# Finer start-up loads: first x blocks and first adjacency tile split in two, with the opening layer-norm work interleaved into the first sub-tiles

A Trainium2 kernel in raw Bass, reviewed for correctness before it was run.

## The reference

~~~python
import numpy as np
import jax
import jax.numpy as jnp
def _softmax(x, axis=-1):
    return jax.nn.softmax(x, axis=axis)
def _gelu(x):
    return jax.nn.gelu(x, approximate=True)
def _silu(x):
    return jax.nn.silu(x)
def _sigmoid(x):
    return jax.nn.sigmoid(x)
def _layernorm(x, axis=-1, eps=1e-05):
    m = jnp.mean(x, axis=axis, keepdims=True)
    v = jnp.var(x, axis=axis, keepdims=True)
    return (x - m) / jnp.sqrt(v + eps)
def _scatter_add(tgt, idx, src, axis=0):
    return tgt.at[idx].add(src)
def _segment_sum(src, seg, n):
    return jax.ops.segment_sum(src, seg, n)
kernel_name = 'mk_adj_preln_d4_adj_r2_2ba728'
def setup_inputs(seed: int=0):
    np.random.seed(seed)
    _w = jnp.asarray
    def _rec_inputs():
        import jax
        import jax.numpy as jnp
        _gk = jax.random.key(seed)
        x = -0.0005207 + 1.001 * jax.random.normal(jax.random.fold_in(_gk, 1), (4096, 128), jnp.float32)
        _a = jax.random.bernoulli(jax.random.fold_in(_gk, 2), 0.00390625, (4096, 4096))
        _a = jnp.logical_or(_a, jnp.eye(4096, dtype=bool))
        _af = _a.astype(jnp.float32)
        _af = _af * jax.random.uniform(jax.random.fold_in(_gk, 3), (4096, 4096), jnp.float32, 0.05, 1)
        adj = _af
        return (x, adj)
    x, adj = _rec_inputs()
    def _L0_gnn_setup():
        import jax, jax.numpy as jnp
        import numpy as np
        N = 8192
        IN_DIM = 128
        OUT_DIM = 128
        def _message(X, A, W):
            deg = jnp.sum(A, axis=1, keepdims=True)
            A_norm = A / jnp.where(deg > 0, deg, 1.0)
            return A_norm @ X @ W
        key = jax.random.key(seed)
        k1, k2, k3, k4 = jax.random.split(key, 4)
        X = jax.random.normal(k1, (N, IN_DIM), dtype=jnp.float32)
        A = jax.random.uniform(k2, (N, N), dtype=jnp.float32)
        W_in = jax.random.normal(k3, (IN_DIM, OUT_DIM), dtype=jnp.float32) / np.sqrt(IN_DIM)
        W_out = jax.random.normal(k4, (IN_DIM, OUT_DIM), dtype=jnp.float32) / np.sqrt(IN_DIM)
        return {'X': X, 'A': A, 'W_in': W_in, 'W_out': W_out}
    _L0_gnn_all = _L0_gnn_setup()
    _L0_gnn_in = {k: v for k, v in _L0_gnn_all.items() if k in ('W_in', 'W_out')}
    del _L0_gnn_all
    def _L1_gnn_setup():
        import jax, jax.numpy as jnp
        import numpy as np
        N = 8192
        U = 128
        AVG_DEGREE = 32
        key = jax.random.key(seed)
        kx, ka, kw = jax.random.split(key, 3)
        x = jax.random.normal(kx, (N, U), dtype=jnp.float32)
        adj = (jax.random.uniform(ka, (N, N)) < AVG_DEGREE / N).astype(jnp.float32)
        W = jax.random.normal(kw, (U, U), dtype=jnp.float32) * 0.05
        b = jnp.zeros((U,), dtype=jnp.float32)
        return {'x': x, 'adj': adj, 'W': W, 'b': b}
    _L1_gnn_all = _L1_gnn_setup()
    _L1_gnn_in = {k: v for k, v in _L1_gnn_all.items() if k in ('W', 'b')}
    del _L1_gnn_all
    def _L2_gnn_setup():
        import jax, jax.numpy as jnp
        import numpy as np
        N = 4096
        F = 128
        U = 128
        EDGE_P = 0.002
        def adj_norm(adj):
            a_hat = adj + jnp.eye(adj.shape[0], dtype=adj.dtype)
            d_inv_sqrt = jax.lax.rsqrt(jnp.sum(a_hat, axis=-1))
            return a_hat * d_inv_sqrt[:, None] * d_inv_sqrt[None, :]
        key = jax.random.key(seed)
        k1, k2, k3 = jax.random.split(key, 3)
        a = (jax.random.uniform(k1, (N, N)) < EDGE_P).astype(jnp.float32)
        adj = jnp.maximum(a, a.T)
        x = jax.random.normal(k2, (N, F), dtype=jnp.float32)
        W = jax.random.normal(k3, (F, U), dtype=jnp.float32) * 0.05
        b = jnp.zeros((U,), dtype=jnp.float32)
        return {'x': x, 'adj': adj, 'W': W, 'b': b}
    _L2_gnn_all = _L2_gnn_setup()
    _L2_gnn_in = {k: v for k, v in _L2_gnn_all.items() if k in ('W', 'b')}
    del _L2_gnn_all
    def _L3_gnn_setup():
        import jax, jax.numpy as jnp
        import numpy as np
        N = 8192
        C = 128
        F = 128
        key = jax.random.key(seed)
        k1, k2, k3, k4 = jax.random.split(key, 4)
        X = jax.random.normal(k1, (N, C), dtype=jnp.float32)
        adj = jax.random.uniform(k2, (N, N), dtype=jnp.float32)
        W = jax.random.normal(k3, (C, F), dtype=jnp.float32) * 0.05
        b = jax.random.normal(k4, (F,), dtype=jnp.float32) * 0.05
        return {'X': X, 'adj': adj, 'W': W, 'b': b}
    _L3_gnn_all = _L3_gnn_setup()
    _L3_gnn_in = {k: v for k, v in _L3_gnn_all.items() if k in ('W', 'b')}
    del _L3_gnn_all
    return {'x': x, 'adj': adj, 'L0_gnn_W_in': _L0_gnn_in['W_in'], 'L0_gnn_W_out': _L0_gnn_in['W_out'], 'L1_gnn_W': _L1_gnn_in['W'], 'L1_gnn_b': _L1_gnn_in['b'], 'L2_gnn_W': _L2_gnn_in['W'], 'L2_gnn_b': _L2_gnn_in['b'], 'L3_gnn_W': _L3_gnn_in['W'], 'L3_gnn_b': _L3_gnn_in['b']}
def reference(x, adj, L0_gnn_W_in, L0_gnn_W_out, L1_gnn_W, L1_gnn_b, L2_gnn_W, L2_gnn_b, L3_gnn_W, L3_gnn_b):
    import jax
    import jax.numpy as jnp
    def _L0_gnn_ref(X, A, W_in, W_out):
        import jax, jax.numpy as jnp
        import numpy as np
        N = 8192
        IN_DIM = 128
        OUT_DIM = 128
        def _message(X, A, W):
            deg = jnp.sum(A, axis=1, keepdims=True)
            A_norm = A / jnp.where(deg > 0, deg, 1.0)
            return A_norm @ X @ W
        X_in = _message(X, A, W_in)
        X_out = _message(X, A.T, W_out)
        return X_in + X_out
    def _L1_gnn_ref(x, adj, W, b):
        import jax, jax.numpy as jnp
        import numpy as np
        N = 8192
        U = 128
        AVG_DEGREE = 32
        adj = jax.lax.stop_gradient(adj)
        neigh1 = adj @ x
        x1 = jax.nn.swish(neigh1 @ W + b)
        neigh2 = adj @ x1
        x2 = jax.nn.swish(neigh2 @ W + b)
        return x2
    def _L2_gnn_ref(x, adj, W, b):
        import jax, jax.numpy as jnp
        import numpy as np
        N = 4096
        F = 128
        U = 128
        EDGE_P = 0.002
        def adj_norm(adj):
            a_hat = adj + jnp.eye(adj.shape[0], dtype=adj.dtype)
            d_inv_sqrt = jax.lax.rsqrt(jnp.sum(a_hat, axis=-1))
            return a_hat * d_inv_sqrt[:, None] * d_inv_sqrt[None, :]
        adj_n = adj_norm(adj)
        h = adj_n @ x
        h = h @ W + b
        return jax.nn.relu(h)
    def _L3_gnn_ref(X, adj, W, b):
        import jax, jax.numpy as jnp
        import numpy as np
        N = 8192
        C = 128
        F = 128
        adj_hat = adj + jnp.eye(adj.shape[0], dtype=adj.dtype)
        d_inv_sqrt = 1.0 / jnp.sqrt(jnp.sum(adj_hat, axis=1))
        adj_norm = adj_hat * d_inv_sqrt[:, None] * d_inv_sqrt[None, :]
        out = adj_norm @ (X @ W) + b
        return jax.nn.relu(out)
    h = jnp.maximum(_layernorm(x, axis=-1), 0.0)
    x = x + _L0_gnn_ref(h, adj, L0_gnn_W_in, L0_gnn_W_out)
    h = jnp.maximum(_layernorm(x, axis=-1), 0.0)
    x = x + _L1_gnn_ref(h, adj, L1_gnn_W, L1_gnn_b)
    h = jnp.maximum(_layernorm(x, axis=-1), 0.0)
    x = x + _L2_gnn_ref(h, adj, L2_gnn_W, L2_gnn_b)
    h = jnp.maximum(_layernorm(x, axis=-1), 0.0)
    x = x + _L3_gnn_ref(h, adj, L3_gnn_W, L3_gnn_b)
    return x
_drawn_inputs = setup_inputs
def setup_inputs(seed=0):
    import zlib
    import numpy as np
    out = dict(_drawn_inputs(seed))
    spreads = {'L1_gnn_b': (0.0, 0.1), 'L2_gnn_b': (0.0, 0.531)}
    factors = {'L3_gnn_b': 7.403}
    for name, (base, spread) in spreads.items():
        noise = np.random.default_rng([zlib.crc32(name.encode()), seed]).standard_normal(out[name].shape)
        drawn = base * np.exp(spread * noise) if base else spread * noise
        out[name] = jnp.asarray(drawn.astype(out[name].dtype))
    for name, factor in factors.items():
        out[name] = (out[name] * factor).astype(out[name].dtype)
    return out
~~~

## The kernel before

This version passed the check below.

~~~python
from contextlib import ExitStack
import concourse.bass as bass
from concourse import mybir
F32 = mybir.dt.float32
F32R = mybir.dt.float32r
ALU = mybir.AluOpType
ACT = mybir.ActivationFunctionType
AX_X = mybir.AxisListType.X
P = 128
EPS = 1e-5
def build_gnn_stack(nc, x, adj, adj_t, w_in, w_out, w1, b1, w2, b2, w3, b3, out):
    NB, D = x.shape[1], x.shape[2]
    assert D == P and NB == 32
    GB = 4
    GW = GB * P
    CB = 2 * GB
    CW = CB * P
    NG = NB // CB
    NQ = NB // GB
    NS = NB
    UNITS = NG * NG
    US = 2 * CB
    SWEEPS = 4
    RING = 8
    S0 = UNITS * US
    ctx = ExitStack()
    with ctx:
        def sb(name, shape, dt=F32):
            return ctx.enter_context(nc.sbuf_tensor(name, shape, dt))
        def sem(name):
            return ctx.enter_context(nc.semaphore(name))
        x_sb = sb("x_sb", [P, NB, D])
        h_hi = [sb(f"h_hi{i}", [P, NB, D], F32R) for i in range(2)]
        h_lo = [sb(f"h_lo{i}", [P, NB, D], F32R) for i in range(2)]
        raw = sb("raw", [P, 4, 2 * CW])
        a_hi = sb("a_hi", [P, RING, CW], F32R)
        a_lo = sb("a_lo", [P, RING, CW], F32R)
        acc = sb("acc", [P, NB * P])
        prod_t = sb("prod_t", [P, 2, GW])
        w_sb = sb("w_sb", [P, 5, D])
        b_sb = sb("b_sb", [P, 3, D])
        ident = sb("ident", [P, P])
        ident_r = sb("ident_r", [P, P], F32R)
        row_part = sb("row_part", [P, NB, NG])
        col_part = sb("col_part", [P, NB, NG])
        deg = sb("deg", [P, 4, CB])
        deg_sum = sb("deg_sum", [P, NB])
        inv = sb("inv", [P, 2, CB])
        d_isqrt = sb("d_isqrt", [P, NB])
        zt = sb("zt", [P, GW])
        act_raw = sb("act_raw", [P, GW])
        stats = sb("stats", [P, GB, 6])
        mv = sb("mv", [P, GB, 2])
        std = sb("std", [P, GB])
        rstd = sb("rstd", [P, GB])
        lnscale = sb("lnscale", [P, GB])
        lnbias = sb("lnbias", [P, GB])
        table_warm = sb("table_warm", [P, 1])
        eps_sb = sb("eps_sb", [P, 1])
        minus_half = sb("minus_half", [P, 1])
        newton = sb("newton", [P, 3, GB])
        banks = [ctx.enter_context(nc.psum_tensor(f"bank{i}", [P, GW], F32)) for i in range(8)]
        out_ps = (banks[0:2], banks[2:4])
        col_ps = banks[4:6]
        z_ps = banks[6:8]
        stats0 = zt[:, 0:6 * NB].rearrange("p (b s) -> p b s", s=6)
        mv0 = zt[:, 256:256 + 2 * NB].rearrange("p (b s) -> p b s", s=2)
        std0, rstd0, bias0 = (zt[:, 384 + i * NB:384 + (i + 1) * NB] for i in range(3))
        x_in = [sem(f"x_in{i}") for i in range(NG)]
        const_in = sem("const_in")
        ident_made = sem("ident_made")
        eps_made = sem("eps_made")
        tile_in = [sem(f"tile_in{i}") for i in range(4)]
        stats0_ready = sem("stats0_ready")
        mv0_ready = sem("mv0_ready")
        std0_ready = sem("std0_ready")
        rstd0_ready = sem("rstd0_ready")
        bias0_ready = sem("bias0_ready")
        sub_hi = sem("sub_hi")
        sub_lo = sem("sub_lo")
        sub_used = sem("sub_used")
        acc_ready = sem("acc_ready")
        prod_ready = sem("prod_ready")
        z_ready = sem("z_ready")
        z_free = sem("z_free")
        zt_ready = sem("zt_ready")
        silu_ready = sem("silu_ready")
        x_upd = sem("x_upd")
        stats_ready = sem("stats_ready")
        mv_ready = sem("mv_ready")
        std_ready = sem("std_ready")
        rstd_ready = sem("rstd_ready")
        newton_done = sem("newton_done")
        lnscale_ready = sem("lnscale_ready")
        lnbias_ready = sem("lnbias_ready")
        act_ready = sem("act_ready")
        h_hi_ready = sem("h_hi_ready")
        h_ready = sem("h_ready")
        deg_step = sem("deg_step")
        dsq_ready = sem("dsq_ready")
        out_done = sem("out_done")
        def n_of0(u, s):
            return u * US + s
        def n_of(sweep, g, s):
            return S0 + ((sweep - 1) * NG + g) * NS + s
        tiles = []
        for u in range(UNITS):
            c, g = u // NG, u % NG
            tiles += [(adj_t, g, c * GB + t) for t in range(GB)] + [(adj, c, g * GB + t) for t in range(GB)]
        for sweep in range(1, SWEEPS + 1):
            tiles += [(adj_t, g, t) for g in range(NG) for t in range(NB // 2)]
        def sub_raw(n):
            return raw[:, n // 2 % 4, n % 2 * CW:(n % 2 + 1) * CW]
        def sub(t, n):
            return t[:, n % RING, :]
        def split_n(sweep, q):
            return (sweep + 1) * NQ + q
        LN_BEFORE = {0: 0, 2: NQ, 3: 2 * NQ}
        SET_OF = {-1: 0, 0: 1, 1: 0, 2: 1, 3: 0}
        W_OF = {1: 2, 2: 2, 3: 3, 4: 4}
        B_OF = {1: 0, 2: 0, 3: 1, 4: 2}
        def z_col(c, half):
            return 2 * c + half if c < NG - 1 else 14 + half
        def z_row(g, half):
            return 6 + 2 * g + half
        def z_of(sweep, q):
            return 16 + (sweep - 1) * NQ + q
        def prod_col(c, half):
            return 2 * c + half
        def prod_of(sweep, q):
            return 2 * NG + (sweep - 1) * NQ + q
        LATER = 8
        AT_PROD, AT_WEIGHTS = (3, 4), (1, 3)
        AT_Z = 5
        AT_SILU = {1: 8, 2: 7}
        AT_STATS = 8
        AT_AFFINE = 11
        AT_HI = {1: 8, 2: 13, 3: 13}
        AT_LO = {1: 9, 2: 14, 3: 14}
        AT_OWN = 20
        COL_PROD, COL_WEIGHTS, COL_DEG, COL_ADD = (3, 4), (1, 3), 2, (5, 7)
        ROW_ACC, ROW_WEIGHTS, ROW_DEG, ROW_ADD = (11, 13), (1, 3), 2, (4, 6)
        ROW_STATS, ROW_STD, ROW_AFFINE, ROW_HI, ROW_LO = (5, 9), (7, 11), (8, 12), (10, 14), (11, 15)
        END_ROW_WEIGHTS, END_COL_WEIGHTS, END_COL_PROD = (1, 2), (3, 5), (3, 4)
        END_ROW_DEG, END_COL_DEG, END_ROW_ADD, END_COL_ADD = 2, 3, (4, 5), (6, 8)
        END_STATS, END_STD, END_AFFINE, END_HI, END_LO = (7, 11), (9, 13), (10, 14), (12, 16), (13, 17)
        END_DSQ = (20, 22, 23)
        FIRST_STATS = {(0, 1): 1, (1, 1): 2, (2, 1): 3}
        FIRST_STD = {(0, 3): 1, (1, 3): 2, (2, 3): 3}
        FIRST_AFFINE = {(0, 4): 1, (1, 4): 2, (2, 4): 3}
        FIRST_HI = {(0, 6): 2, (0, 12): 3, (1, 6): 4, (1, 12): 5, (2, 6): 6, (2, 12): 7}
        FIRST_LO = {(0, 7): 2, (0, 13): 3, (1, 7): 4, (1, 13): 5, (2, 7): 6, (2, 13): 7}
        def halves(at, s):
            return [h for h in range(2) if at[h] == s]
        def late(at, s):
            return [h for h in range(2) if at is not None and at + h * LATER == s]
        def before(sweep, g):
            return (sweep, g - 1) if g else (sweep - 1, NG - 1)
        block = ctx.enter_context(nc.Block())
        @block.sync
        def _(sp):
            def load_x(i):
                sp.dma_start(x_sb[:, i * CB:(i + 1) * CB, :], x[:, i * CB:(i + 1) * CB, :]).then_inc(x_in[i], 16)
            def load_tile(m):
                source, g, t = tiles[m]
                if m >= 4:
                    sp.wait_ge(sub_lo, 2 * (m - 4) + 2)
                sp.dma_start(raw[:, m % 4, :], source[g, t].rearrange("p b n -> p (b n)")).then_inc(tile_in[m % 4], 16)
            load_x(0)
            load_tile(0)
            load_tile(1)
            load_x(1)
            load_tile(2)
            load_tile(3)
            for i in (2, 3):
                load_x(i)
            for i, w in enumerate((w_in, w_out, w1, w2, w3)):
                sp.dma_start(w_sb[:, i, :], w).then_inc(const_in, 16)
            for i, b in enumerate((b1, b2, b3)):
                sp.dma_start(b_sb[:, i, :], b.rearrange("(a n) -> a n", a=1).to_broadcast([P, D])).then_inc(const_in, 16)
            for m in range(4, len(tiles)):
                load_tile(m)
            for q in range(NQ):
                sp.wait_ge(x_upd, 2 * NQ + q + 1)
                sp.dma_start(out[:, GB * q:GB * q + GB, :], x_sb[:, GB * q:GB * q + GB, :]).then_inc(out_done, 16)
            sp.wait_ge(out_done, 16 * NQ)
        @block.gpsimd
        def _(pool):
            pool.memset(eps_sb[:, :], EPS).then_inc(eps_made, 1)
            pool.memset(ident[:, :], 0.0).then_inc(ident_made, 1)
            pool.memset(minus_half[:, :], -0.5)
            pool.wait_ge(ident_made, 1)
            pool.affine_select(out=ident[:, :], in_=ident[:, :], compare_op=ALU.not_equal, fill=1.0,
                               base=0, pattern=[[-1, P]], channel_multiplier=1).then_inc(ident_made, 1)
            for sweep in (2, 3):
                for q in range(NQ):
                    n = LN_BEFORE[sweep] + q
                    pool.wait_ge(mv_ready, n + 1)
                    pool.tensor_tensor(std[:, :], mv[:, :, 1], eps_sb[:, :].to_broadcast([P, GB]), ALU.add)\
                        .then_inc(std_ready, 1)
                    pool.wait_ge(std_ready, n + 1)
                    pool.tensor_tensor(rstd[:, :], std[:, :], minus_half[:, :].to_broadcast([P, GB]), ALU.pow)\
                        .then_inc(rstd_ready, 1)
        @block.scalar
        def _(act):
            act.wait_ge(eps_made, 1)
            act.activation(table_warm[:, :], eps_sb[:, :], ACT.Sqrt)
            def hi(n, accum=None):
                m = n // 2
                if n % 2 == 0:
                    act.wait_ge(tile_in[m % 4], 16 * (m // 4) + 16)
                if n >= RING:
                    act.wait_ge(sub_used, n - RING + 1)
                if accum is None:
                    act.activation(sub(a_hi, n), sub_raw(n), ACT.Copy).then_inc(sub_hi, 1)
                else:
                    act.activation(sub(a_hi, n), sub_raw(n), ACT.Copy, accum_out=accum).then_inc(sub_hi, 1)
            def first_std(i):
                act.wait_ge(mv0_ready, i + 1)
                act.activation(std0[:, i * CB:(i + 1) * CB], mv0[:, i * CB:(i + 1) * CB, 1], ACT.Sqrt,
                               bias=eps_sb[:, 0:1]).then_inc(std0_ready, 1)
            def ln_std(q):
                n = LN_BEFORE[0] + q
                act.wait_ge(mv_ready, n + 1)
                act.activation(std[:, :], mv[:, :, 1], ACT.Sqrt, bias=eps_sb[:, 0:1]).then_inc(std_ready, 1)
            def split_hi(sweep, q):
                m = split_n(sweep, q)
                act.wait_ge(act_ready, m + 1)
                act.activation(h_hi[SET_OF[sweep]][:, GB * q:GB * q + GB, :],
                               act_raw[:, :].rearrange("p (b f) -> p b f", b=GB), ACT.Copy).then_inc(h_hi_ready, 1)
            def first_relu(q):
                act.wait_ge(bias0_ready, GB * q // CB + 1)
                if q > 0:
                    act.wait_ge(h_ready, split_n(-1, q))
                for b in range(GB):
                    n = GB * q + b
                    last = act.activation(act_raw[:, b * D:(b + 1) * D], x_sb[:, n, :], ACT.Relu,
                                          bias=bias0[:, n:n + 1], scale=rstd0[:, n:n + 1])
                last.then_inc(act_ready, 1)
                split_hi(-1, q)
            def ln_relu(sweep, q):
                act.wait_ge(lnbias_ready, LN_BEFORE[sweep] + q + 1)
                act.wait_ge(h_ready, split_n(sweep, q))
                for b in range(GB):
                    last = act.activation(act_raw[:, b * D:(b + 1) * D], x_sb[:, GB * q + b, :], ACT.Relu,
                                          bias=lnbias[:, b:b + 1], scale=lnscale[:, b:b + 1])
                last.then_inc(act_ready, 1)
                split_hi(sweep, q)
            def col_out(c, half):
                act.wait_ge(sub_used, n_of0(c * NG + NG - 1, US - 1) + 1)
                if c > 0:
                    act.wait_ge(z_ready, z_col(c - 1, half) + 1)
                act.activation(prod_t[:, half, :], col_ps[half][:, :], ACT.Copy).then_inc(prod_ready, 1)
            def prod_out(sweep, g, half):
                act.wait_ge(sub_used, n_of(sweep, g, NS - 1) + 1)
                act.wait_ge(z_ready, z_of(sweep, 2 * g + half) - 1)
                act.activation(prod_t[:, half, :], out_ps[g % 2][half][:, :], ACT.Copy).then_inc(prod_ready, 1)
            def silu(sweep, q):
                act.wait_ge(zt_ready, z_of(sweep, q) - 16 + 1)
                if sweep == 1:
                    act.wait_ge(h_ready, split_n(1, q))
                    act.activation(act_raw[:, :], zt[:, :], ACT.Silu).then_inc(act_ready, 1)
                else:
                    act.activation(zt[:, :], zt[:, :], ACT.Silu).then_inc(silu_ready, 1)
            first_std(0)
            first_relu(0)
            first_relu(1)
            for u in range(UNITS):
                c, g = u // NG, u % NG
                for s in range(US):
                    hi(n_of0(u, s), col_part[:, CB * c + s, g:g + 1] if s < CB else row_part[:, CB * g + s - CB, c:c + 1])
                    if (u, s) in FIRST_STD:
                        first_std(FIRST_STD[u, s])
                    if (u, s) in FIRST_HI:
                        first_relu(FIRST_HI[u, s])
                    if c > 0 and g == 0:
                        for half in halves(COL_PROD, s):
                            col_out(c - 1, half)
                    if c == NG - 1 and g > 0:
                        for half in halves(ROW_STD, s):
                            ln_std(2 * (g - 1) + half)
                        for half in halves(ROW_HI, s):
                            ln_relu(0, 2 * (g - 1) + half)
                    if u == 0 and s == 0:
                        act.wait_ge(ident_made, 2)
                        act.activation(ident_r[:, :], ident[:, :], ACT.Copy).then_inc(ident_made, 1)
            for sweep in range(1, SWEEPS + 1):
                for g in range(NG):
                    ps, pg = before(sweep, g)
                    for s in range(NS):
                        hi(n_of(sweep, g, s))
                        if ps == 0:
                            for half in halves(END_COL_PROD, s):
                                col_out(NG - 1, half)
                            for half in halves(END_STD, s):
                                ln_std(2 * pg + half)
                            for half in halves(END_HI, s):
                                ln_relu(0, 2 * pg + half)
                            if s == END_DSQ[1]:
                                act.wait_ge(dsq_ready, 1)
                                act.activation(d_isqrt[:, :], d_isqrt[:, :], ACT.Sqrt).then_inc(dsq_ready, 1)
                            continue
                        for half in halves(AT_PROD, s):
                            prod_out(ps, pg, half)
                        if ps in (1, 2):
                            for half in late(AT_SILU[ps], s):
                                silu(ps, 2 * pg + half)
                        if ps == 1:
                            for half in late(AT_HI[ps], s):
                                split_hi(ps, 2 * pg + half)
                        if ps in (2, 3):
                            for half in late(AT_HI[ps], s):
                                ln_relu(ps, 2 * pg + half)
            for half in range(2):
                prod_out(SWEEPS, NG - 1, half)
        @block.vector
        def _(dve):
            def lo(n):
                dve.wait_ge(sub_hi, n + 1)
                dve.tensor_tensor(sub(a_lo, n), sub_raw(n), sub(a_hi, n).bitcast(F32), ALU.subtract).then_inc(sub_lo, 1)
            def first_stats(i):
                dve.wait_ge(x_in[i], 16)
                for b in range(i * CB, (i + 1) * CB):
                    last = dve.bn_stats(stats0[:, b, :], x_sb[:, b, :])
                last.then_inc(stats0_ready, 1)
                dve.wait_ge(stats0_ready, i + 1)
                for b in range(i * CB, (i + 1) * CB):
                    last = dve.bn_aggr(mv0[:, b, :], stats0[:, b, :])
                last.then_inc(mv0_ready, 1)
            def first_affine(i):
                cols = slice(i * CB, (i + 1) * CB)
                dve.wait_ge(std0_ready, i + 1)
                dve.reciprocal(rstd0[:, cols], std0[:, cols]).then_inc(rstd0_ready, 1)
                dve.wait_ge(rstd0_ready, i + 1)
                dve.scalar_tensor_tensor(out=bias0[:, cols], in0=mv0[:, cols, 0], scalar=-1.0, in1=rstd0[:, cols],
                                         op0=ALU.mult, op1=ALU.mult).then_inc(bias0_ready, 1)
            def split_lo(sweep, q):
                dst = SET_OF[sweep]
                dve.wait_ge(h_hi_ready, split_n(sweep, q) + 1)
                dve.tensor_tensor(h_lo[dst][:, GB * q:GB * q + GB, :],
                                  act_raw[:, :].rearrange("p (b f) -> p b f", b=GB),
                                  h_hi[dst][:, GB * q:GB * q + GB, :].bitcast(F32), ALU.subtract).then_inc(h_ready, 1)
            def ln_stats(sweep, q):
                n = LN_BEFORE[sweep] + q
                for b in range(GB):
                    last = dve.bn_stats(stats[:, b, :], x_sb[:, GB * q + b, :])
                last.then_inc(stats_ready, 1)
                dve.wait_ge(stats_ready, n + 1)
                for b in range(GB):
                    last = dve.bn_aggr(mv[:, b, :], stats[:, b, :])
                last.then_inc(mv_ready, 1)
            def ln_affine(sweep, q):
                n = LN_BEFORE[sweep] + q
                if sweep == 0:
                    dve.wait_ge(std_ready, n + 1)
                    dve.reciprocal(rstd[:, :], std[:, :]).then_inc(rstd_ready, 1)
                    dve.wait_ge(rstd_ready, n + 1)
                    dve.tensor_copy(lnscale[:, :], rstd[:, :]).then_inc(lnscale_ready, 1)
                else:
                    m = 3 * (n - LN_BEFORE[2])
                    dve.wait_ge(rstd_ready, n + 1)
                    dve.tensor_tensor(newton[:, 0, :], rstd[:, :], rstd[:, :], ALU.mult).then_inc(newton_done, 1)
                    dve.tensor_tensor(newton[:, 1, :], rstd[:, :], d_isqrt[:, GB * q:GB * q + GB], ALU.mult)\
                       .then_inc(newton_done, 1)
                    dve.wait_ge(newton_done, m + 1)
                    dve.scalar_tensor_tensor(out=newton[:, 2, :], in0=newton[:, 0, :], scalar=-0.5, in1=std[:, :],
                                             op0=ALU.mult, op1=ALU.mult).then_inc(newton_done, 1)
                    dve.wait_ge(newton_done, m + 3)
                    dve.scalar_tensor_tensor(out=lnscale[:, :], in0=newton[:, 2, :], scalar=1.5, in1=newton[:, 1, :],
                                             op0=ALU.add, op1=ALU.mult).then_inc(lnscale_ready, 1)
                dve.wait_ge(lnscale_ready, n + 1)
                dve.scalar_tensor_tensor(out=lnbias[:, :], in0=mv[:, :, 0], scalar=-1.0, in1=lnscale[:, :],
                                         op0=ALU.mult, op1=ALU.mult).then_inc(lnbias_ready, 1)
            links = [0]
            def link(ins):
                links[0] += 1
                ins.then_inc(deg_step, 1)
                dve.wait_ge(deg_step, links[0])
            def inverse_degree(dst, part):
                link(dve.tensor_reduce(deg[:, 0, :], part, AX_X, ALU.add))
                link(dve.tensor_scalar(deg[:, 1, :], deg[:, 0, :], 0.0, None, ALU.max))
                link(dve.tensor_scalar(deg[:, 2, :], deg[:, 0, :], 0.0, None, ALU.is_le))
                link(dve.tensor_tensor(deg[:, 3, :], deg[:, 1, :], deg[:, 2, :], ALU.add))
                link(dve.reciprocal(dst, deg[:, 3, :]))
            def column_degrees(c):
                dve.wait_ge(sub_hi, n_of0(c * NG + NG - 1, CB - 1) + 1)
                inverse_degree(inv[:, 1, :], col_part[:, CB * c:CB * c + CB, :])
            def row_degrees(g):
                dve.wait_ge(sub_hi, n_of0((NG - 1) * NG + g, US - 1) + 1)
                inverse_degree(inv[:, 0, :], row_part[:, CB * g:CB * g + CB, :])
            def acc_out(c, g, half):
                dve.wait_ge(sub_used, n_of0(c * NG + g, CB - 1) + 1)
                part = acc[:, g * CW + half * GW:g * CW + (half + 1) * GW]
                src = out_ps[g % 2][half][:, :]
                if c == 0:
                    dve.tensor_copy(part, src).then_inc(acc_ready, 1)
                else:
                    dve.tensor_tensor(part, src, part, ALU.add).then_inc(acc_ready, 1)
            def add_scaled(zi, half, block0, which):
                dve.wait_ge(z_ready, zi + 1)
                if zi > 0:
                    dve.wait_ge(z_free, zi)
                for b in range(GB):
                    last = dve.scalar_tensor_tensor(out=x_sb[:, block0 + b, :], in0=z_ps[half][:, b * D:(b + 1) * D],
                                                    scalar=inv[:, which, half * GB + b:half * GB + b + 1],
                                                    in1=x_sb[:, block0 + b, :], op0=ALU.mult, op1=ALU.add)
                last.then_inc(z_free, 1)
            def z_out(sweep, q):
                zi = z_of(sweep, q)
                half = q % 2
                dve.wait_ge(z_ready, zi + 1)
                z4 = z_ps[half][:, :].rearrange("p (b f) -> p b f", b=GB)
                zt4 = zt[:, :].rearrange("p (b f) -> p b f", b=GB)
                if (sweep - 2) * NQ + q > 0:
                    dve.wait_ge(x_upd, (sweep - 2) * NQ + q)
                if sweep in (1, 2):
                    if q > 0 or sweep == 2:
                        dve.wait_ge(act_ready, split_n(1, q if sweep == 1 else NQ))
                    bias = b_sb[:, B_OF[sweep]:B_OF[sweep] + 1, :].to_broadcast([P, GB, D])
                    ins = dve.tensor_tensor(zt4, z4, bias, ALU.add)
                else:
                    for b in range(GB):
                        ins = dve.scalar_tensor_tensor(out=zt[:, b * D:(b + 1) * D], in0=z_ps[half][:, b * D:(b + 1) * D],
                                                       scalar=d_isqrt[:, GB * q + b:GB * q + b + 1],
                                                       in1=b_sb[:, B_OF[sweep], :], op0=ALU.mult, op1=ALU.add)
                ins.then_inc(zt_ready, 1)
                if sweep in (3, 4):
                    dve.wait_ge(zt_ready, zi - 16 + 1)
                    dve.scalar_tensor_tensor(out=x_sb[:, GB * q:GB * q + GB, :], in0=zt4, scalar=0.0,
                                             in1=x_sb[:, GB * q:GB * q + GB, :], op0=ALU.max, op1=ALU.add)\
                       .then_inc(x_upd, 1)
            def x_plus_silu(q):
                dve.wait_ge(silu_ready, q + 1)
                dve.tensor_tensor(x_sb[:, GB * q:GB * q + GB, :], zt[:, :].rearrange("p (b f) -> p b f", b=GB),
                                  x_sb[:, GB * q:GB * q + GB, :], ALU.add).then_inc(x_upd, 1)
            first_stats(0)
            first_affine(0)
            split_lo(-1, 0)
            split_lo(-1, 1)
            for u in range(UNITS):
                c, g = u // NG, u % NG
                for s in range(US):
                    lo(n_of0(u, s))
                    if (u, s) in FIRST_STATS:
                        first_stats(FIRST_STATS[u, s])
                    if (u, s) in FIRST_AFFINE:
                        first_affine(FIRST_AFFINE[u, s])
                    if (u, s) in FIRST_LO:
                        split_lo(-1, FIRST_LO[u, s])
                    for half in halves(ROW_ACC, s):
                        acc_out(c, g, half)
                    if c > 0 and g == 0:
                        if s == COL_DEG:
                            column_degrees(c - 1)
                        for half in halves(COL_ADD, s):
                            add_scaled(z_col(c - 1, half), half, CB * (c - 1) + GB * half, 1)
                    if c == NG - 1 and g > 0:
                        if s == ROW_DEG:
                            row_degrees(g - 1)
                        for half in halves(ROW_ADD, s):
                            add_scaled(z_row(g - 1, half), half, CB * (g - 1) + GB * half, 0)
                        for half in halves(ROW_STATS, s):
                            dve.wait_ge(z_free, z_row(g - 1, half) + 1)
                            ln_stats(0, 2 * (g - 1) + half)
                        for half in halves(ROW_AFFINE, s):
                            ln_affine(0, 2 * (g - 1) + half)
                        for half in halves(ROW_LO, s):
                            split_lo(0, 2 * (g - 1) + half)
            for sweep in range(1, SWEEPS + 1):
                for g in range(NG):
                    ps, pg = before(sweep, g)
                    for s in range(NS):
                        lo(n_of(sweep, g, s))
                        if ps == 0:
                            if s == END_ROW_DEG:
                                row_degrees(pg)
                            if s == END_COL_DEG:
                                column_degrees(NG - 1)
                            for half in halves(END_ROW_ADD, s):
                                add_scaled(z_row(pg, half), half, CB * pg + GB * half, 0)
                            for half in halves(END_COL_ADD, s):
                                add_scaled(z_col(NG - 1, half), half, CB * pg + GB * half, 1)
                            for half in halves(END_STATS, s):
                                dve.wait_ge(z_free, z_col(NG - 1, half) + 1)
                                ln_stats(0, 2 * pg + half)
                            for half in halves(END_AFFINE, s):
                                ln_affine(0, 2 * pg + half)
                            for half in halves(END_LO, s):
                                split_lo(0, 2 * pg + half)
                            if s == END_DSQ[0]:
                                link(dve.tensor_reduce(deg_sum[:, :], row_part[:, :, :], AX_X, ALU.add))
                                dve.tensor_scalar(d_isqrt[:, :], deg_sum[:, :], 1.0, None, ALU.add).then_inc(dsq_ready, 1)
                            if s == END_DSQ[2]:
                                dve.wait_ge(dsq_ready, 2)
                                dve.reciprocal(d_isqrt[:, :], d_isqrt[:, :]).then_inc(dsq_ready, 1)
                                dve.wait_ge(dsq_ready, 3)
                            continue
                        for half in late(AT_Z, s):
                            z_out(ps, 2 * pg + half)
                        if ps in (2, 3):
                            for half in late(AT_STATS, s):
                                if ps == 2:
                                    x_plus_silu(2 * pg + half)
                                dve.wait_ge(x_upd, (ps - 2) * NQ + 2 * pg + half + 1)
                                ln_stats(ps, 2 * pg + half)
                            for half in late(AT_AFFINE, s):
                                ln_affine(ps, 2 * pg + half)
                        if ps in (1, 2, 3):
                            for half in late(AT_LO[ps], s):
                                split_lo(ps, 2 * pg + half)
            for half in range(2):
                z_out(SWEEPS, 2 * (NG - 1) + half)
        @block.tensor
        def _(pe):
            def products(n, hi_w, lo_w, bank, start, stop):
                hi_a, lo_a = sub(a_hi, n), sub(a_lo, n)
                pe.wait_ge(sub_hi, n + 1)
                for weights in (hi_w, lo_w):
                    for half in range(2):
                        pe.matmul(bank[half][:, :], weights, hi_a[:, half * GW:(half + 1) * GW],
                                  start=start and weights is hi_w, stop=False)
                pe.wait_ge(sub_lo, n + 1)
                for half in range(2):
                    last = pe.matmul(bank[half][:, :], hi_w, lo_a[:, half * GW:(half + 1) * GW], start=False, stop=stop)
                last.then_inc(sub_used, 1)
            def weight_product(zi, half, src, w):
                if zi >= 2:
                    pe.wait_ge(z_free if zi < 18 else zt_ready, zi - 1 if zi < 18 else zi - 2 - 16 + 1)
                for b in range(GB):
                    last = pe.matmul(z_ps[half][:, b * D:(b + 1) * D], src[:, b * P:(b + 1) * P], w_sb[:, w, :],
                                     start=True, stop=True)
                last.then_inc(z_ready, 1)
            def col_weights(c, half):
                pe.wait_ge(prod_ready, prod_col(c, half) + 1)
                weight_product(z_col(c, half), half, prod_t[:, half, :], 1)
            def row_weights(g, half):
                pe.wait_ge(acc_ready, 2 * ((NG - 1) * NG + g) + half + 1)
                weight_product(z_row(g, half), half, acc[:, g * CW + half * GW:g * CW + (half + 1) * GW], 0)
            def finish(sweep, g, half):
                pe.wait_ge(prod_ready, prod_of(sweep, 2 * g + half) + 1)
                weight_product(z_of(sweep, 2 * g + half), half, prod_t[:, half, :], W_OF[sweep])
            def identity_product(sweep, g, bank):
                src = SET_OF[sweep - 1]
                for half in range(2):
                    for b in range(GB):
                        for part in (h_hi[src], h_lo[src]):
                            pe.matmul(bank[half][:, b * P:(b + 1) * P], part[:, CB * g + GB * half + b, :], ident_r[:, :],
                                      start=False, stop=False, skip_group_check=True)
            for u in range(UNITS):
                c, g = u // NG, u % NG
                if u >= 2:
                    pe.wait_ge(acc_ready, 2 * (u - 1))
                for s in range(CB):
                    if u == 0 and s % GB == 0:
                        pe.wait_ge(h_ready, s // GB + 1)
                    k = CB * c + s
                    products(n_of0(u, s), h_hi[0][:, k, :], h_lo[0][:, k, :], out_ps[g % 2], s == 0, s == CB - 1)
                    if c > 0 and g == 0:
                        for half in halves(COL_WEIGHTS, s):
                            if c == 1 and half == 0:
                                pe.wait_ge(const_in, 16 * 8)
                            col_weights(c - 1, half)
                    if c == NG - 1 and g > 0:
                        for half in halves(ROW_WEIGHTS, s):
                            row_weights(g - 1, half)
                if c > 0 and g == 0:
                    pe.wait_ge(prod_ready, prod_col(c - 1, 1) + 1)
                for s in range(CB):
                    k = CB * g + s
                    if c == 0 and s % GB == 0:
                        pe.wait_ge(h_ready, k // GB + 1)
                    products(n_of0(u, CB + s), h_hi[0][:, k, :], h_lo[0][:, k, :], col_ps,
                             g == 0 and s == 0, g == NG - 1 and s == CB - 1)
            pe.wait_ge(ident_made, 3)
            for sweep in range(1, SWEEPS + 1):
                hi_set, lo_set = h_hi[SET_OF[sweep - 1]], h_lo[SET_OF[sweep - 1]]
                for g in range(NG):
                    ps, pg = before(sweep, g)
                    bank = out_ps[g % 2]
                    if sweep == 1 and g < 2:
                        pe.wait_ge(acc_ready, 2 * (UNITS - 1 + g))
                    else:
                        pe.wait_ge(prod_ready, prod_of(sweep, 2 * g) - 2)
                    for s in range(NS):
                        if g == 0 and s % GB == 0:
                            pe.wait_ge(h_ready, split_n(sweep - 1, s // GB) + 1)
                        products(n_of(sweep, g, s), hi_set[:, s, :], lo_set[:, s, :], bank, s == 0, s == NS - 1)
                        if sweep >= 3 and s == AT_OWN:
                            identity_product(sweep, g, bank)
                        if ps == 0:
                            for half in halves(END_ROW_WEIGHTS, s):
                                row_weights(pg, half)
                            for half in halves(END_COL_WEIGHTS, s):
                                col_weights(NG - 1, half)
                            continue
                        for half in halves(AT_WEIGHTS, s):
                            finish(ps, pg, half)
            for half in range(2):
                finish(SWEEPS, NG - 1, half)
_INS = ['x', 'adj', 'L0_gnn_W_in', 'L0_gnn_W_out', 'L1_gnn_W', 'L1_gnn_b', 'L2_gnn_W', 'L2_gnn_b',
        'L3_gnn_W', 'L3_gnn_b']
_BLOCKS = 32
def _tiled(a):
    n = a.shape[0]
    return a.reshape(n // 256, 2, 128, n // 1024, 1024).transpose(3, 0, 2, 1, 4)
def kernel(**inputs):
    import numpy as _np
    import concourse.bacc as _bacc
    from concourse import mybir as _mybir
    from concourse.bass_utils import run_bass_kernel_spmd as _run
    laid = {}
    for name in _INS:
        a = _np.asarray(inputs[name])
        if name == 'x':
            laid['x'] = a.reshape(_BLOCKS, 128, 128).transpose(1, 0, 2)
        elif name == 'adj':
            laid['adj'] = _tiled(a)
            laid['adj_t'] = _tiled(a.T)
        else:
            laid[name] = a
    nc = _bacc.Bacc("TRN2", target_bir_lowering=False, num_devices=1)
    arrays, args = {}, []
    for name in laid:
        a = _np.ascontiguousarray(laid[name])
        arrays[f"in_{name}_dram"] = a
        args.append(nc.dram_tensor(f"in_{name}_dram", a.shape, _mybir.dt.from_np(a.dtype), kind="ExternalInput").ap())
    args.append(nc.dram_tensor("out_0_dram", (128, _BLOCKS, 128), _mybir.dt.float32, kind="ExternalOutput").ap())
    build_gnn_stack(nc, *args)
    r = _run(nc, [arrays], core_ids=[0])
    got = _np.asarray(r.results[0]["out_0_dram"]).reshape(128, _BLOCKS, 128)
    return _np.ascontiguousarray(got.transpose(1, 0, 2).reshape(_BLOCKS * 128, 128))
~~~

## The change

The change shortens the start of the kernel. The first eight blocks of x arrive as two loads of four, and the first 256-row adjacency tile arrives as two half loads, so that ScalarE can split sub-tile 0 while the second half is still on its way. The first layer norm is cut into five pieces given by `FIRST`. Its relu and hi/lo split steps move into the first trips of the sub-tile loop, and the `ident_r` copy is pushed to the end of unit 0.

~~~diff
--- before.py
+++ after.py
@@ -65,9 +65,9 @@
         z_ps = banks[6:8]
         stats0 = zt[:, 0:6 * NB].rearrange("p (b s) -> p b s", s=6)
         mv0 = zt[:, 256:256 + 2 * NB].rearrange("p (b s) -> p b s", s=2)
         std0, rstd0, bias0 = (zt[:, 384 + i * NB:384 + (i + 1) * NB] for i in range(3))
-        x_in = [sem(f"x_in{i}") for i in range(NG)]
+        x_in = [sem(f"x_in{i}") for i in range(NG + 1)]
         const_in = sem("const_in")
         ident_made = sem("ident_made")
         eps_made = sem("eps_made")
         tile_in = [sem(f"tile_in{i}") for i in range(4)]
@@ -110,10 +110,15 @@
         for sweep in range(1, SWEEPS + 1):
             tiles += [(adj_t, g, t) for g in range(NG) for t in range(NB // 2)]
         def sub_raw(n):
             return raw[:, n // 2 % 4, n % 2 * CW:(n % 2 + 1) * CW]
+        def landed(n):
+            return 16 * (n // 8) + 16 + (16 if n // 2 % 4 == 0 and n > 0 else 0)
         def sub(t, n):
             return t[:, n % RING, :]
+        FIRST = ((0, GB), (GB, CB)) + tuple((i * CB, (i + 1) * CB) for i in range(1, NG))
+        def first_of(q):
+            return q if q < 2 else q // 2 + 1
         def split_n(sweep, q):
             return (sweep + 1) * NQ + q
         LN_BEFORE = {0: 0, 2: NQ, 3: 2 * NQ}
         SET_OF = {-1: 0, 0: 1, 1: 0, 2: 1, 3: 0}
@@ -144,13 +149,13 @@
         END_ROW_WEIGHTS, END_COL_WEIGHTS, END_COL_PROD = (1, 2), (3, 5), (3, 4)
         END_ROW_DEG, END_COL_DEG, END_ROW_ADD, END_COL_ADD = 2, 3, (4, 5), (6, 8)
         END_STATS, END_STD, END_AFFINE, END_HI, END_LO = (7, 11), (9, 13), (10, 14), (12, 16), (13, 17)
         END_DSQ = (20, 22, 23)
-        FIRST_STATS = {(0, 1): 1, (1, 1): 2, (2, 1): 3}
-        FIRST_STD = {(0, 3): 1, (1, 3): 2, (2, 3): 3}
-        FIRST_AFFINE = {(0, 4): 1, (1, 4): 2, (2, 4): 3}
-        FIRST_HI = {(0, 6): 2, (0, 12): 3, (1, 6): 4, (1, 12): 5, (2, 6): 6, (2, 12): 7}
-        FIRST_LO = {(0, 7): 2, (0, 13): 3, (1, 7): 4, (1, 13): 5, (2, 7): 6, (2, 13): 7}
+        FIRST_STATS = {(0, 0): 1, (0, 2): 2, (1, 1): 3, (2, 1): 4}
+        FIRST_STD = {(0, 0): 1, (0, 4): 2, (1, 3): 3, (2, 3): 4}
+        FIRST_AFFINE = {(0, 0): 1, (0, 5): 2, (1, 4): 3, (2, 4): 4}
+        FIRST_HI = {(0, 1): 1, (0, 7): 2, (0, 12): 3, (1, 6): 4, (1, 12): 5, (2, 6): 6, (2, 12): 7}
+        FIRST_LO = {(0, 1): 1, (0, 8): 2, (0, 13): 3, (1, 7): 4, (1, 13): 5, (2, 7): 6, (2, 13): 7}
         def halves(at, s):
             return [h for h in range(2) if at[h] == s]
         def late(at, s):
             return [h for h in range(2) if at is not None and at + h * LATER == s]
@@ -159,21 +164,26 @@
         block = ctx.enter_context(nc.Block())
         @block.sync
         def _(sp):
             def load_x(i):
-                sp.dma_start(x_sb[:, i * CB:(i + 1) * CB, :], x[:, i * CB:(i + 1) * CB, :]).then_inc(x_in[i], 16)
+                b0, b1 = FIRST[i]
+                sp.dma_start(x_sb[:, b0:b1, :], x[:, b0:b1, :]).then_inc(x_in[i], 16)
             def load_tile(m):
                 source, g, t = tiles[m]
                 if m >= 4:
                     sp.wait_ge(sub_lo, 2 * (m - 4) + 2)
                 sp.dma_start(raw[:, m % 4, :], source[g, t].rearrange("p b n -> p (b n)")).then_inc(tile_in[m % 4], 16)
+            def load_first_tile(half):
+                sp.dma_start(raw[:, 0, half * CW:(half + 1) * CW], adj_t[0, 0, :, half, :]).then_inc(tile_in[0], 16)
             load_x(0)
-            load_tile(0)
+            load_first_tile(0)
+            load_x(1)
+            load_first_tile(1)
             load_tile(1)
-            load_x(1)
+            load_x(2)
             load_tile(2)
             load_tile(3)
-            for i in (2, 3):
+            for i in (3, 4):
                 load_x(i)
             for i, w in enumerate((w_in, w_out, w1, w2, w3)):
                 sp.dma_start(w_sb[:, i, :], w).then_inc(const_in, 16)
             for i, b in enumerate((b1, b2, b3)):
@@ -205,21 +215,20 @@
         def _(act):
             act.wait_ge(eps_made, 1)
             act.activation(table_warm[:, :], eps_sb[:, :], ACT.Sqrt)
             def hi(n, accum=None):
-                m = n // 2
-                if n % 2 == 0:
-                    act.wait_ge(tile_in[m % 4], 16 * (m // 4) + 16)
+                if n % 2 == 0 or n == 1:
+                    act.wait_ge(tile_in[n // 2 % 4], landed(n))
                 if n >= RING:
                     act.wait_ge(sub_used, n - RING + 1)
                 if accum is None:
                     act.activation(sub(a_hi, n), sub_raw(n), ACT.Copy).then_inc(sub_hi, 1)
                 else:
                     act.activation(sub(a_hi, n), sub_raw(n), ACT.Copy, accum_out=accum).then_inc(sub_hi, 1)
             def first_std(i):
                 act.wait_ge(mv0_ready, i + 1)
-                act.activation(std0[:, i * CB:(i + 1) * CB], mv0[:, i * CB:(i + 1) * CB, 1], ACT.Sqrt,
-                               bias=eps_sb[:, 0:1]).then_inc(std0_ready, 1)
+                b0, b1 = FIRST[i]
+                act.activation(std0[:, b0:b1], mv0[:, b0:b1, 1], ACT.Sqrt, bias=eps_sb[:, 0:1]).then_inc(std0_ready, 1)
             def ln_std(q):
                 n = LN_BEFORE[0] + q
                 act.wait_ge(mv_ready, n + 1)
                 act.activation(std[:, :], mv[:, :, 1], ACT.Sqrt, bias=eps_sb[:, 0:1]).then_inc(std_ready, 1)
@@ -228,9 +237,9 @@
                 act.wait_ge(act_ready, m + 1)
                 act.activation(h_hi[SET_OF[sweep]][:, GB * q:GB * q + GB, :],
                                act_raw[:, :].rearrange("p (b f) -> p b f", b=GB), ACT.Copy).then_inc(h_hi_ready, 1)
             def first_relu(q):
-                act.wait_ge(bias0_ready, GB * q // CB + 1)
+                act.wait_ge(bias0_ready, first_of(q) + 1)
                 if q > 0:
                     act.wait_ge(h_ready, split_n(-1, q))
                 for b in range(GB):
                     n = GB * q + b
@@ -262,14 +271,14 @@
                     act.activation(act_raw[:, :], zt[:, :], ACT.Silu).then_inc(act_ready, 1)
                 else:
                     act.activation(zt[:, :], zt[:, :], ACT.Silu).then_inc(silu_ready, 1)
             first_std(0)
-            first_relu(0)
-            first_relu(1)
             for u in range(UNITS):
                 c, g = u // NG, u % NG
                 for s in range(US):
                     hi(n_of0(u, s), col_part[:, CB * c + s, g:g + 1] if s < CB else row_part[:, CB * g + s - CB, c:c + 1])
+                    if u == 0 and s == 0:
+                        first_relu(0)
                     if (u, s) in FIRST_STD:
                         first_std(FIRST_STD[u, s])
                     if (u, s) in FIRST_HI:
                         first_relu(FIRST_HI[u, s])
@@ -280,9 +289,9 @@
                         for half in halves(ROW_STD, s):
                             ln_std(2 * (g - 1) + half)
                         for half in halves(ROW_HI, s):
                             ln_relu(0, 2 * (g - 1) + half)
-                    if u == 0 and s == 0:
+                    if u == 0 and s == US - 1:
                         act.wait_ge(ident_made, 2)
                         act.activation(ident_r[:, :], ident[:, :], ACT.Copy).then_inc(ident_made, 1)
             for sweep in range(1, SWEEPS + 1):
                 for g in range(NG):
@@ -319,17 +328,17 @@
                 dve.wait_ge(sub_hi, n + 1)
                 dve.tensor_tensor(sub(a_lo, n), sub_raw(n), sub(a_hi, n).bitcast(F32), ALU.subtract).then_inc(sub_lo, 1)
             def first_stats(i):
                 dve.wait_ge(x_in[i], 16)
-                for b in range(i * CB, (i + 1) * CB):
+                for b in range(*FIRST[i]):
                     last = dve.bn_stats(stats0[:, b, :], x_sb[:, b, :])
                 last.then_inc(stats0_ready, 1)
                 dve.wait_ge(stats0_ready, i + 1)
-                for b in range(i * CB, (i + 1) * CB):
+                for b in range(*FIRST[i]):
                     last = dve.bn_aggr(mv0[:, b, :], stats0[:, b, :])
                 last.then_inc(mv0_ready, 1)
             def first_affine(i):
-                cols = slice(i * CB, (i + 1) * CB)
+                cols = slice(*FIRST[i])
                 dve.wait_ge(std0_ready, i + 1)
                 dve.reciprocal(rstd0[:, cols], std0[:, cols]).then_inc(rstd0_ready, 1)
                 dve.wait_ge(rstd0_ready, i + 1)
                 dve.scalar_tensor_tensor(out=bias0[:, cols], in0=mv0[:, cols, 0], scalar=-1.0, in1=rstd0[:, cols],
@@ -434,14 +443,14 @@
                 dve.tensor_tensor(x_sb[:, GB * q:GB * q + GB, :], zt[:, :].rearrange("p (b f) -> p b f", b=GB),
                                   x_sb[:, GB * q:GB * q + GB, :], ALU.add).then_inc(x_upd, 1)
             first_stats(0)
             first_affine(0)
-            split_lo(-1, 0)
-            split_lo(-1, 1)
             for u in range(UNITS):
                 c, g = u // NG, u % NG
                 for s in range(US):
                     lo(n_of0(u, s))
+                    if u == 0 and s == 0:
+                        split_lo(-1, 0)
                     if (u, s) in FIRST_STATS:
                         first_stats(FIRST_STATS[u, s])
                     if (u, s) in FIRST_AFFINE:
                         first_affine(FIRST_AFFINE[u, s])
~~~

## The check

The check is the build for the chip, then a run in the instruction-level simulator with its race detector on. The run must end, and the outputs must be finite and agree with the reference within bounds. The ways it can end:

A. it passes
B. a data race: two accesses to the same memory (SBUF, PSUM or DRAM) that nothing orders, a PSUM bank conflict among them
C. a semaphore race: a wait that different increments can meet, or an increment or clear that is not ordered with a wait and can change what the wait sees
D. deadlock or hang: instructions wait on each other for ever, whether the build finds the cycle, the simulator stops, or the run times out
E. NaN or inf turns up in an output or on the way
F. wrong values: finite, but they differ from the reference by more than the check allows
G. a read of memory that was never written or still holds another tile's data, or an access out of bounds
H. the build refuses the kernel: no space, an operand or instruction that the hardware rules do not allow, or a check of the builder such as low-precision accumulation
I. the chip stops the program with an error

## The review, before the run

**`tile_in[0]`, the place of least trust.** `load_first_tile(0)` and `load_first_tile(1)` both end in `.then_inc(tile_in[0], 16)`. Between them SP issues only `load_x(1)`, with no wait, so both halves can be in flight together.

ScalarE's `hi(0)` waits for `landed(0)` = 16, and `hi(1)` waits for `landed(1)` = 32. The wait for 32 is sound, because it is the full sum.

The wait for 16 is not tied to the first half. The Trainium skill's DMA page says each of a DMA's engines posts its own increment as its share lands, and that two in-flight DMAs on one semaphore can fill an intermediate count together. Each half covers 128 partitions, so 16 engines take part. Eight engines that have finished both halves already make 16, while the other eight still owe part of `raw[:, 0, 0:CW]`. Sharing a queue does not repair this.

The second DMA's increment is also not ordered after ScalarE's wait for 16, since nothing flows from ACT back to SP before it.

The old code avoided this situation. Load m+4 on the same semaphore follows `sp.wait_ge(sub_lo, 2 * (m - 4) + 2)`, which follows ACT's wait for tile m. Every `x_in[i]` has one DMA. `const_in` and `out_done` are waited on only at their totals (16·8 and 16·NQ). The new wait for 16 is the only intermediate wait with two increments in flight.

**Later tile counts.** For n = 8, `landed` gives 16+16+16 = 48, which is two halves plus tile 4. For n = 10 it gives 32 on `tile_in[1]`. Slots 1 to 3 get no extra 16. Safe.

**Shapes.** `adj_t[0, 0, :, half, :]` is [128, 1024] and matches `raw[:, 0, half * CW:(half + 1) * CW]`. `tiles[0]` is indeed `(adj_t, 0, 0)`.

**`FIRST` pieces.** They are (0,4), (4,8), (8,16), (16,24), (24,32), with five `x_in` semaphores. `first_of` maps q = 0..7 to 0, 1, 2, 2, 3, 3, 4, 4, which matches the blocks each relu reads. `stats0`, `mv0`, `std0`, `rstd0` and `bias0` are written in disjoint columns. The `i + 1` waits count 1 to 5. Safe.

**Deadlock at the start.**
- ACT runs `first_std(0)`, `hi(0)`, `first_relu(0)`, `first_std(1)`, `hi(1)`, `first_relu(1)`.
- DVE runs stats and affine 0, `lo(0)`, `split_lo(-1, 0)`, stats and affine 1, `lo(1)`, `split_lo(-1, 1)`.
- `first_std(1)` needs `mv0_ready` 2, which DVE reaches after `split_lo(-1, 0)`; that needs only `h_hi_ready` 1, already given.
- `first_relu(1)` needs `bias0_ready` 2 and `h_ready` 1, and both come before DVE's wait for `h_hi_ready` 2.
- Piece 2 runs stats at s=2, std at s=4, affine at s=5, relu at s=7 and lo at s=8. No cycle.

**Ring and PE.** `hi(8)` waits for `sub_used` 1. PE's product 0 needs `h_ready` 1, and s=4 needs 2, both reached by DVE at s=1. Unit 1's column products need `h_ready` 3 and 4, given at (0,8) and (0,13). Safe.

**`act_raw`.** Each `first_relu(q)` with q > 0 waits for `h_ready` q, so the previous `split_lo` is done. Safe.

**`ident_r`.** The copy moves to s = 15 of unit 0 and still raises `ident_made` to 3 before PE's `wait_ge(ident_made, 3)`. Safe.

**Numerics, banks and space.** The arithmetic and PSUM use are unchanged. One semaphore is added and no SBUF.

If the detector treats DMAs of one queue as completing in order, the kernel would pass. If it reports the unordered read of `raw` instead, the label would be a data race.

Chances: A 19%, B 7%, C 70%, D 1%, E 0.5%, F 0.5%, G 1%, H 0.5%, I 0.5%.

Forecast: C

## The result

The version failed with a semaphore race.

~~~text
SemaphoreRace: Activation (I-927) waits for semaphore $108 tile_in0 >= 16, which can be met by SP (I-53) (incremented it to 16) and also by SP (I-55) (incremented it to 32): on hardware the wait may pass after either.
~~~

## Why

**The lines.** The old `load_tile(0)` was one DMA. The new code replaces it with `load_first_tile(0)` and `load_first_tile(1)`, and both end in `.then_inc(tile_in[0], 16)`. SP issues only `load_x(1)` between them and waits for nothing.

**The waits.** ScalarE takes its count from `landed(n)`.
- For n = 0 the last term is zero, so `landed(0)` is 16.
- For n = 1, `n // 2 % 4` is 0 and n is above 0, so `landed(1)` is 32.
- For n = 8 it is 48.

So `hi(0)` is the only wait for 16 on this semaphore.

**The message.** It names a wait for `tile_in0 >= 16` on Activation. It also names two SP increments, one to 16 and one to 32. By these values they are the two half loads: the next load of that slot, tile 4, would raise the count to 48. That load also sits behind `sp.wait_ge(sub_lo, 2 * (m - 4) + 2)`.

Nothing makes SP hold the second half until ScalarE has passed the wait for 16. The second increment is therefore not ordered with the wait, and either DMA can contribute to the 16.

The intended meaning, "the first half has landed", is not what the count says. It says only that sixteen units have arrived from two DMAs.

**Why the old form passed.** With one DMA per tile, the next increment of `tile_in[0]` came from tile 4. SP issues tile 4 only after `sub_lo` reaches 2. VectorE raises `sub_lo` to 2 after `lo(1)`, which waits for `sub_hi`, which ScalarE raises after its wait for the tile. That chain orders each increment behind the previous wait. `const_in` and `out_done` do take several DMAs in flight, but they are waited on only at their totals.

**Smallest repair (not run).** Give the first half its own semaphore.
- `load_first_tile(0)` increments a new semaphore, and `hi(0)` waits for 16 on it.
- `load_first_tile(1)` keeps `tile_in[0]`, and `hi(1)` waits for 16 there.
- The extra term in `landed` goes, so n = 8 waits for 32 again.

Each of these two semaphores then has one DMA in flight between waits. Tile 4 still follows `sub_lo` 2, and hence `hi(1)`. By the code, this removes the cause and keeps the early start of sub-tile 0.

A second form is to let `hi(0)` wait for 32, the full sum. That also removes the ambiguity, but it gives up what the split was for. It is not run either.

**What has no part in it.** The five pieces of `FIRST` use five `x_in` semaphores with one DMA each. `first_of`, the moved relu and split steps and the later `ident_r` copy do not touch `tile_in[0]`.

**Not settled.** The output shows one race and no further result. It does not show whether the rest of the changed version is right, or whether the simulated values were affected.

## On a chip

Yes, it can do harm: the Trainium skill's DMA page says that engines post their increments separately and that two DMAs in flight on one semaphore can meet a count before the earlier one has fully landed, and it reports stale partitions seen on trn2 from this pattern. Here, by the code, ScalarE could read stale bytes of `raw[:, 0, 0:CW]` into `a_hi` and into the `col_part` sum. How often the timing would allow it was not run.

## The review in hindsight

The review named the cause and chose the right letter. The deciding step was to compare the intermediate wait with the number of DMAs in flight: "The new wait for 16 is the only intermediate wait with two increments in flight." The tool's message has the same wait, and by its values, 16 and 32, its two increments are the two half loads that the review named. The contrast with the old `sub_lo` chain explained why the earlier version passed with the same kind of semaphore. The review also rightly refused to let the shared SP queue stand in for an ordering. It proposed no repair, and its other checks were not tested by this run, which reports only the one race.

## What to carry to other kernels

When one load is split into several, count how many DMAs can now be in flight on its semaphore. A wait for the full sum of every DMA that can have been issued on the semaphore by then covers them all, but a wait for part of what the DMAs in flight together add does not say which of them has landed, even when all are issued from one queue. Give each part that is waited on separately its own semaphore, or put a wait on the issuing engine that orders the next increment after the consumer's wait. If a semaphore is used again, check that its next increment cannot help to meet the earlier wait in either form.
